# A change to a kernel

A Trainium2 kernel in raw Bass. Each change is traced through the code before it is run; then its result is given, and at the end why.

## The inputs

From the reference program:

~~~python
kernel_name = 'mk_prb_d1_jaxref_r8_00d929'
~~~

The reference program's inputs, by name, type and shape:

~~~text
L0_attn_x: float32 [32, 256, 128]
L0_attn_Wq: float32 [128, 128]
L0_attn_bq: float32 [128]
L0_attn_Wk: float32 [128, 128]
L0_attn_bk: float32 [128]
L0_attn_Wv: float32 [128, 128]
L0_attn_bv: float32 [128]
L0_attn_Wm: float32 [128, 128]
L0_attn_bm: float32 [128]
L0_ffn_w_ln1: float32 [128]
L0_ffn_Wq: float32 [128, 1024]
L0_ffn_Wkva: float32 [128, 48]
L0_ffn_Wkvb: float32 [16, 512]
L0_ffn_Wo: float32 [1024, 128]
L0_ffn_w_ln2: float32 [128]
L0_ffn_Wgate: float32 [128, 8]
L0_ffn_expert_bias: float32 [8]
L0_ffn_Wg: float32 [8, 128, 64]
L0_ffn_Wu: float32 [8, 128, 64]
L0_ffn_Wd: float32 [8, 64, 128]
L0_ffn_sWg: float32 [1, 128, 64]
L0_ffn_sWu: float32 [1, 128, 64]
L0_ffn_sWd: float32 [1, 64, 128]
~~~

## The kernel

This version passes the check below. Parts that the changes do not touch are left out, as marked.

~~~python
from contextlib import ExitStack
import numpy as np
import concourse.bass as bass
from concourse import mybir
F32 = mybir.dt.float32
F32R = mybir.dt.float32r
BF16 = mybir.dt.bfloat16
ALU = mybir.AluOpType
ACT = mybir.ActivationFunctionType
AX = mybir.AxisListType
H = 16
D = 128
S = 256
# ... lines 14 to 19 stand in the diff
        self.e, self.had = e, {}
    def wait_ge(self, sem, value):
        if self.had.get(id(sem), 0) < value:
            self.had[id(sem)] = value
            self.e.wait_ge(sem, value)
def bc(ap, n):
    return ap.unsqueeze(1).broadcast_to([ap.shape[0], n, ap.shape[1]])
def bl(ap, n):
    return ap.unsqueeze(len(ap.shape)).broadcast_to([*ap.shape, n])
def build(nc, I, out, NB):
    with ExitStack() as ctx:
        def sb(name, shape, dt=F32):
            return ctx.enter_context(nc.sbuf_tensor(name, shape, dt))
        def sem(name):
            return ctx.enter_context(nc.semaphore(name))
        MX = ctx.enter_context(nc.psum_tensor("psm", [128, 2, 512], F32))
        EX = ctx.enter_context(nc.psum_tensor("pse", [128, 2, 512], F32))
# ... lines 37 to 44 stand in the diff
        same = sb("same", [32, S], F32R)
        ks2 = [sb(f"ks2{i}", [98, S], F32R) for i in range(2)]
        vA = [sb(f"vA{i}", [128, 2, H, 9]) for i in range(3)]
        vB = [sb(f"vB{i}", [128, 2, 17]) for i in range(3)]
        PTs = sb("PT", [128, 4, 2, 512])
        PT = [PTs[:, i] for i in range(4)]
        R0 = [sb(f"R0{i}", [128, H, 8]) for i in range(2)]
        R1 = [sb(f"R1{i}", [128, H, 4]) for i in range(2)]
        negm = [sb(f"negm{i}", [128, 32]) for i in range(2)]
        cA = sb("cA", [128, 2, 32], BF16)
        cB = sb("cB", [128, 2, 32], F32R)
# ... lines 56 to 58 left out
        cs4 = sb("cs4", [128, 3, S])
        kcs = sb("kcs", [96, 2, S])
# ... lines 61 to 79 left out
        pA = sb("pA", [128, 3, 2, S], BF16)
        tc_ = sb("tc_", [128, 2, 2, S])
        ts_ = sb("ts_", [128, 2, 2, S])
        fA, rA = ts_[:, 0], ts_[:, 1]
        pB = sb("pB", [128, 2, 3, 2, S], F32R)
        kt_ = sb("kt_", [96, 2, S])
        OT = [sb(f"OT{i}", [128, 512]) for i in range(2)]
        rden = [sb(f"rden{i}", [128, 16]) for i in range(2)]
        AT = sb("AT", [128, 2, 128])
        BT = sb("BT", [128, 2, 256])
# ... lines 90 to 93 left out
        x2 = sb("x2", [128, 512], F32R)
        x2lo = sb("x2lo", [128, 512], F32R)
        hT = sb("hT", [128, 5, 512])
        th = [sb(f"th{i}", [128, 512]) for i in range(2)]
        cbs = [sb(f"cbs{i}", [128, 512]) for i in range(2)]
        st = sb("st", [128, 8, 6])
        mv = sb("mv", [128, 8, 2])
        sm = sb("sm", [128, 8, 16])
        rt = sb("rt", [128, 12, 4, 8])
        rs = sb("rs", [128, 12, 4])
# ... lines 104 to 110 stand in the diff
        d_aw, d_ar = ([sem(f"d_a{n}{i}") for i in range(2)] for n in "wr")
        d_a0 = sem("d_a0")
        d_bw = [sem(f"d_bw{i}") for i in range(2)]
        d_br = [[sem(f"d_br{i}{j}") for j in range(2)] for i in range(2)]
        d_mk = sem("d_mk")
        d_c = [sem(f"d_c{i}") for i in range(2)]
        d_o = [sem(f"d_o{i}") for i in range(2)]
        s_mx, s_mr, s_ex, s_pt, s_pv, s_ot = (sem(n) for n in ("s_mx", "s_mr", "s_ex", "s_pt", "s_pv", "s_ot"))
        s_sd = sem("s_sd")
        s_full, s_free = ([sem(f"s_{n}{i}") for i in range(3)] for n in ("full", "free"))
        s_rm, s_cc = sem("s_rm"), sem("s_cc")
        s_st1, s_pw1, s_st2, s_pw2, s_xn, s_xt = (sem(n) for n in ("s_st1", "s_pw1", "s_st2", "s_pw2", "s_xn", "s_xt"))
        s_pa0, s_ra, s_pa1, s_pa2 = (sem(n) for n in ("s_pa0", "s_ra", "s_pa1", "s_pa2"))
# ... lines 124 to 131 stand in the diff
        raw2 = BT[:, 0].rearrange("p (g r) -> p g r", g=4)
        raw3 = PTs[:, 2, 0].rearrange("p (g c) -> p g c", g=4)
        selw = OT[1][0:16].rearrange("p (f m) -> p f m", f=4)
        stage = pB[:].rearrange("p u k a t -> p (u k a t)").bitcast(F32)
        sqk, sx, skk = stage[:, 0:256], stage[:, 256:768], stage[:, 768:960]
        w1, w2 = cols[:, 2:3], cols[:, 3:4]
        TH = (0, 1, 3, 4, 2)
        WQK, WIDB, WX, WKK, WN, WMASK, WV = range(1, 8)
        WGU, WSEL, WD, WGW = 3, 4, 5, 6
        use, turns, ends = {}, [0] * 3, [(-99, 0)] * 3
# ... lines 142 to 159 left out
        def seeds(g):
            return 2 * (g // 3) + g % 3 // 2
        block = ctx.enter_context(nc.Block())
        @block.tensor
        def _(e):
            w = Seen(e)
            now = 0
            def mm(o, l, r, start, stop):
                return e.matmul(o, l, r, start=start, stop=stop, skip_group_check=True)
            def mm3(o, l, r, start, stop):
                mm(o, l[0], r[0], start, False)
                mm(o, l[0], r[1], False, False)
                return mm(o, l[1], r[0], False, stop)
# ... lines 173 to 191 stand in the diff
                keys, queries = slice(128 * kt, 128 * kt + 128), slice(32 * (q0 + i), 32 * (q0 + i) + 32)
                o = MX[:, i].rearrange("p (h q) -> p h q", h=H)
                if kt == q0 // 4:
                    mm(o, ksm[:, (q0 + i) % 4], qsB[s][:, :, queries], True, False)
                else:
                    mm(o, ks1[s][0:96, keys], qsB[s][0:96, :, queries], True, False)
                return mm(o, ks2[s][0:96, keys], qsB[s][0:96, :, queries], False, True)
            def max_unit(br, b, u):
                g = unit(br, b, u)
                if g >= 1:
# ... lines 202 to 210 stand in the diff
                    w.wait_ge(d_mk, 64)
                    w.wait_ge(s_ks, b + 1)
                    if u not in (2, 3):
                        w.wait_ge(s_km, 2 * b + 1 + u // 4)
                if br == 1:
# ... lines 216 to 226 stand in the diff
                if g == 0:
                    for i in range(2):
# ... lines 229 to 240 stand in the diff
                w.wait_ge(s_pt, 3 * n + 3)
                released(w, ("v", "k2")[br], b)
                w.wait_ge(s_sa, 1)
                if n:
                    w.wait_ge(s_ot, n)
                for u in range(3 * hh, 3 * hh + 3):
                    kt, qt, h0 = UNITS[u]
                    for i in range(8):
                        a, j = divmod(i, 4)
                        v = vA[b % 3][:, kt, h0 + i, :] if br == 0 else vB[b % 3][:, kt, :]
                        c = 256 * a + 128 * qt
                        t = mm(PV[32 * j:32 * j + (9, 17)[br], c:c + 128], v,
                               PT[unit(br, b, u) % 4][:, a, 128 * j:128 * j + 128], u == 3 * hh and a == 0, True)
                t.then_inc(s_pv, 1)
            def join_max(br, b):
                bk, f = claim(w, now, 0, "join", br, b)
                w.wait_ge(s_rm, 2 * b + br + 1)
                e.transpose(bk[:, 0:128], R0[br][:].rearrange("p h q -> p (h q)"), ident[:]).then_inc(f, 1)
            def norm(br, b, hh):
# ... lines 260 to 262 left out
                for qt in range(2):
                    for a in range(2):
                        c = 256 * qt + 128 * a
                        t = e.transpose(bk[:, c:c + 128], OT[n % 2][:, 256 * a + 128 * qt:256 * a + 128 * qt + 128], ident[:])
# ... lines 267 to 277 left out
            def prep_qk(b):
                bk, f = claim(w, now, 0, "qk", b)
                released(w, "x", b)
                w.wait_ge(s_wa, WQK)
                mm3(bk[:, 0:256], [wqk[:, u, 0:128] for u in range(2)], xnT, True, True)
                mm3(bk[:, 256:512], [wqk[:, u, 128:256] for u in range(2)], xnT, False, True).then_inc(f, 1)
            def prep_nope(b):
                bk, f = claim(w, now, 0.5, "np", b)
                w.wait_ge(s_wa, WN)
                mm3(bk[:, 0:256], [wqx[:, u, 0:128] for u in range(2)], h1T, True, True)
                mm3(bk[:, 256:512], [wqx[:, u, 128:256] for u in range(2)], h1T, False, True).then_inc(f, 1)
            def prep_v(b):
                bk, f = claim(w, now, 0, "v", b)
                w.wait_ge(s_wa, WV)
                wv = wvA[:].rearrange("p u c -> p (u c)")
                for i in range(2):
                    for x in range(2):
                        t = mm(bk[:, 256 * i:256 * i + 256], xnT[x][:, 128 * i:128 * i + 128], wv, i == 0 and x == 0, x == 1)
                t.then_inc(f, 1)
            def prep_rope(b, a):
                bk, f = claim(w, now, 0, "rope", a, b)
                w.wait_ge(s_wa, WX)
                mm3(bk[:, 0:256], [wqx[:, u, 256 + 128 * a:384 + 128 * a] for u in range(2)], h1T, True, True)
                mm3(bk[:, 256:512], [wqx[:, u, 512 + 128 * a:640 + 128 * a] for u in range(2)], h1T, False, True).then_inc(f, 1)
            def prep_kk(b):
                bk, f = claim(w, now, 0, "kk", b)
                w.wait_ge(s_wa, WKK)
# ... lines 305 to 312 left out
            def tail_in(b):
                bk, f = claim(w, now, 0, "ta", b)
                released(w, "norm", 1, b, 1)
                for qt in range(2):
                    t = e.transpose(bk[:, 128 * qt:128 * qt + 128], AT[:, qt, :], ident[:])
                t.then_inc(f, 1)
                bk, f = claim(w, now, 0, "tb", b)
                for a in range(2):
                    for qt in range(2):
                        c = 256 * a + 128 * qt
                        t = e.transpose(bk[:, c:c + 128], BT[:, qt, 128 * a:128 * a + 128], ident[:])
                t.then_inc(f, 1)
            def tail_out(b):
# ... lines 326 to 328 left out
                for qt in range(2):
                    mm(bk[:, 128 * qt:128 * qt + 128], aT[:, 128 * qt:128 * qt + 128], wmA[:], qt == 0, True)
                for qt in range(2):
                    mm(bk[:, 256 + 128 * qt:384 + 128 * qt], aT[:, 256 + 128 * qt:384 + 128 * qt], wvo[:, 0], False, False)
                    t = mm(bk[:, 256 + 128 * qt:384 + 128 * qt], aT[:, 512 + 128 * qt:640 + 128 * qt], wvo[:, 1], False, True)
# ... lines 334 to 341 left out
            def moe_gate(p):
                bk, f = claim(w, now, 0.5, "gate", p)
                released(w, "mx", p)
                w.wait_ge(s_wb, WGW)
                for i in range(4):
                    t = mm(bk[:, 8 * i:8 * i + 8], x2T[:, 128 * i:128 * i + 128], gw[:], i == 0, True)
# ... lines 348 to 355 left out
            def moe_sel(p, f):
                bk, s = claim(w, now, 0, "sel", f, p)
                released(w, "ct", p)
                w.wait_ge(s_wb, WSEL)
                mm(bk[:], selr[:, f, :], ct2[:], True, True).then_inc(s, 1)
            def moe_g(p, f):
                bk, s = claim(w, now, 0, "g", f, p)
                w.wait_ge(s_wb, WGU)
# ... lines 364 to 368 left out
            def moe_d(p, fs):
                if fs[0] == 4:
                    wd[0] = claim(w, now, 2, "wd", p)
                    w.wait_ge(s_wb, WD)
                bk, s = wd[0]
                for f in fs:
# ... lines 375 to 379 left out
                    t = mm(bk[:], wds[0:M, f, :], hT[0:M, f, :], f == 4, f == 3)
# ... lines 381 to 389 left out
            def setup_wn():
                bk, f = claim(w, now, 0, "wn")
                w.wait_ge(d_w[1], 96)
                for g in range(4):
                    t = mm(bk[:, 64 * g:64 * g + 64], raw[:, g, :], raw2[:, g, :], g == 0, g == 3)
                t.then_inc(f, 1)
            def setup_wvo():
# ... lines 397 to 399 left out
                for g in range(4):
                    t = mm(bk[:, 64 * g:64 * g + 64], raw3[:, g, :], raw2[:, g, :], g == 0, g == 3)
# ... lines 402 to 408 left out
            def setup_row():
                bk, f = claim(w, now, 1, "row")
                w.wait_ge(s_bv, 1)
                mm(bk[:, 0:128], sq[:, 0:128], wmA[:], True, True).then_inc(f, 1)
# ... lines 413 to 420 left out
            now = -26
            prep_rope(0, 1)
            prep_kk(0)
            for c in range(-1, NB + 3):
                n1, n2, q = c + 1, c + 2, c // 2 - 1
                even, odd = c % 2 == 0, c % 2 == 1
                p = q
                before, body, soon, soon3 = 1 <= c <= NB, 0 <= c < NB, c + 2 < NB, c + 3 < NB
                moe, done = 0 <= p < NB // 2, 1 <= p <= NB // 2
# ... lines 430 to 436 stand in the diff
                            setup_wvo()
                        if k == 3:
                            setup_wvt()
                        if k == 5:
                            setup_row()
                    if k == 1:
                        if soon:
                            prep_x(n2)
                        if odd and moe:
# ... lines 446 to 459 left out
                    if k == 6 and n1 < NB:
                        join_max(0, n1)
# ... lines 462 to 464 left out
                        if even and moe:
                            moe_g(p, 0)
                        if odd and moe:
                            moe_sel(p, 2)
                    if k == 10 and odd and moe:
                        moe_g(p, 3)
                    if k == 11:
                        if even and moe:
                            moe_g(p, 1)
# ... lines 474 to 479 stand in the diff
                        pv_half(1, c - 1, 1)
                    if k in (3, 6, 9) and body:
                        pv_half(*((0, c, 0), (0, c, 1), (1, c, 0))[k // 3 - 1])
                    if k == 0:
                        if body:
                            join_max(1, c)
                        if even and done:
                            moe_d(p - 1, (1,))
                    if k == 1 and even and done:
                        moe_d(p - 1, (2, 3))
                    if k == 2:
                        if soon:
                            prep_qk(n2)
                        if even and done:
                            moe_t(p - 1)
                    if k == 3 and n1 < NB:
                        prep_k2(n1)
# ... lines 497 to 530 left out
        def _(e):
# ... lines 532 to 538 left out
            def stats(b):
                c, o = slice(2 * (b % 6), 2 * (b % 6) + 2), 2 * (b % 4)
# ... lines 541 to 548 left out
            def stats2(b):
                c, o = slice(2 * (b % 6), 2 * (b % 6) + 2), 2 * (b % 4)
# ... lines 551 to 556 left out
            def prep_n(b):
                c = slice(2 * (b % 6), 2 * (b % 6) + 2)
                w.wait_ge(s_pw2, 1)
                step(e.tensor_tensor(sm[:, 5, c], sm[:, 1, c], sm[:, 4, c], ALU.mult))
                after()
                for i in range(2):
                    j = 2 * (b % 6) + i
                    e.tensor_scalar(xn[b % 4][:, i, :], xs[:, j, :], sm[:, 6, j:j + 1], sm[:, 1, j:j + 1], ALU.subtract, ALU.mult)
                    t = e.tensor_scalar(h1[:, i, :], xs[:, j, :], sm[:, 6, j:j + 1], sm[:, 5, j:j + 1], ALU.subtract, ALU.mult)
                t.then_inc(s_xn, 1)
            def prep_xlo(b):
                bk, f = arrived(w, "x", b)
                w.wait_ge(s_xt, b + 1)
                e.tensor_tensor(xs2[:, 1], bk[:], xs2[:, 0].bitcast(F32), ALU.subtract).then_inc(f, 1)
# ... lines 571 to 577 stand in the diff
                e.tensor_copy(pA[:, 1], rA[:]).then_inc(s_pa1, 1)
            def prep_blo(b):
                bk, f = arrived(w, "np", b)
                w.wait_ge(s_pb0, b + 1)
                e.tensor_tensor(pB[:, 1, 0], bk[:].rearrange("p (a t) -> p a t", a=2), pB[:, 0, 0].bitcast(F32), ALU.subtract).then_inc(f, 1)
            def prep_rope(b, a):
                bk, f = arrived(w, "rope", a, b)
                bk3 = bk[:].rearrange("p (a t) -> p a t", a=2)
                w.wait_ge(d_w[2], 48)
                w.wait_ge(s_pa2, b + 1)
# ... lines 588 to 592 left out
            def prep_v(b):
# ... lines 594 to 596 left out
                v = bk[:].rearrange("p (i u h d) -> p i h d u", i=2, u=2, h=H)
# ... lines 598 to 612 left out
            def prep_ks(b):
                s = b % 2
                w.wait_ge(s_kt, b + 1)
                if b >= 2:
                    w.wait_ge(s_ex, unit(1, b - 2, 5) + 1)
                w.wait_ge(s_ksi, s + 1)
                step(e.tensor_copy(ks1[s][0:96, :], kt_[:, 0]))
                after()
                e.tensor_tensor(ks2[s][0:96, :], kt_[:, 0], ks1[s][0:96, :].bitcast(F32), ALU.subtract).then_inc(s_ks, 1)
            def max_unit(br, b, u):
# ... lines 623 to 629 stand in the diff
                w.wait_ge(s_mx, g + 1)
                if b >= 1:
                    arrived(w, "join", br, b - 1)
                e.tensor_reduce(red, MX[:].rearrange("p i (c q) -> p (i c) q", q=32), AX.X, ALU.max, apply_transpose=True).then_inc(s_mr, 1)
            def join_max(br, b):
                w.wait_ge(s_mr, unit(br, b, 5) + 1)
                e.tensor_tensor(R0[br][:, :, 4:8], R0[br][:, :, 4:8], R1[br][:], ALU.max).then_inc(s_rm, 1)
            def max_row(br, b):
# ... lines 638 to 644 stand in the diff
                after()
                hi = cc[:, 0] if br == 0 else cc[:, 0].bitcast(F32)
                e.tensor_tensor(cc[:, 1], negm[br][:], hi, ALU.subtract).then_inc(s_cc, 1)
            def norm(br, b, hh):
                o = (4 * b + 2 * br + hh) % 2
                d = (8, 16)[br]
                bk, f = arrived(w, "norm", br, b, hh)
                v = bk[:].rearrange("p (q h r) -> p q h r", q=2, h=8)
                rd = rden[o][:].rearrange("p (q h) -> p q h", q=2)
# ... lines 654 to 658 left out
                dst = (AT, BT)[br][:].rearrange("p q (h r) -> p q h r", r=d)[:, :, 8 * hh:8 * hh + 8, :]
                e.tensor_tensor(dst, v[:, :, :, 0:d], bl(rd, d), ALU.mult).then_inc(f, 1)
# ... lines 661 to 744 left out
                bk, f = arrived(w, "mt", p)
                w.wait_ge(s_z, 2 * p + 2)
                e.tensor_tensor(zz[p % 2][:], bk[:].rearrange("p (i c) -> p i c", i=4), zz[p % 2][:], ALU.add).then_inc(f, 1)
            def split(hi, lo, src):
                step(e.tensor_copy(hi, src))
                after()
                return e.tensor_tensor(lo, src, hi.bitcast(F32), ALU.subtract)
            def setup_qk():
                w.wait_ge(d_w[0], 64)
# ... lines 754 to 760 stand in the diff
                w.wait_ge(d_w[1], 96)
                step(e.tensor_scalar(sx, sx, w1, None, ALU.mult))
                after()
                split(wqx[:, 0, 256:768], wqx[:, 1, 256:768], sx).then_inc(s_wa, 1)
                step(e.tensor_scalar(skk, skk, w1, None, ALU.mult))
                after()
                split(wkk[:, 0], wkk[:, 1], skk).then_inc(s_wa, 1)
                bk, f = arrived(w, "wn")
                wn = OT[0][:, 0:256]
# ... lines 770 to 772 left out
                split(wqx[:, 0, 0:256], wqx[:, 1, 0:256], wn).then_inc(s_wa, 1)
                e.tensor_copy(maskb[:], th[0][:, 0:128]).then_inc(s_wa, 1)
                split(wvA[:, 0], wvA[:, 1], th[1][:, 0:128]).then_inc(s_wa, 1)
# ... lines 776 to 779 left out
            def setup_values():
# ... lines 781 to 783 left out
                e.memset(PV[:], 0.0).then_inc(s_sa, 1)
            def setup_experts(i):
# ... lines 786 to 790 left out
                split(m[:, 0], m[:, 1], v).then_inc(s_wb, 1)
            def setup_rest():
# ... lines 793 to 795 left out
                e.tensor_copy(selr[0:16], selw).then_inc(s_wb, 1)
                e.tensor_scalar(wds[:, 0:4, :], wds[:, 0:4, :], 0.5, None, ALU.mult)
                e.tensor_scalar(wds[0:64, 4, :], wds[0:64, 4, :], 0.5, None, ALU.mult).then_inc(s_wb, 1)
                e.tensor_scalar(gw[:], gw[:], w2, None, ALU.mult).then_inc(s_wb, 1)
# ... lines 800 to 809 left out
            setup_stack(0)
# ... lines 811 to 827 left out
            for c in range(-1, NB + 3):
                n1, n2, p = c + 1, c + 2, c // 2 - 1
                even, odd = c % 2 == 0, c % 2 == 1
                before, body, soon, soon3 = 1 <= c <= NB, 0 <= c < NB, c + 2 < NB, c + 3 < NB
                moe, done = 0 <= p < NB // 2, 1 <= p <= NB // 2
                for k in range(12):
# ... lines 834 to 838 left out
                    if k == 3 and even and done:
                        moe_out(p - 1)
                    if k == 4:
                        if before:
                            tail(c - 1)
                        if n1 < NB:
                            prep_k2(n1)
# ... lines 846 to 865 left out
                    if n1 < NB:
                        max_unit(br, n1, u)
                    if c == -1:
                        if k == 0:
                            setup_experts(0)
                        if k == 1:
                            setup_stack(1)
# ... lines 873 to 890 left out
                    if k == 2:
                        if n1 < NB:
                            prep_ks(n1)
# ... lines 894 to 903 left out
                    if k == 5:
                        if n1 < NB:
                            join_max(0, n1)
                        if soon:
                            prep_rope(n2, 0)
                    if k == 6:
                        if even and moe:
                            moe_ms(p)
                        if n1 < NB:
                            max_row(0, n1)
# ... lines 914 to 928 left out
                    if k == 11:
                        if n1 < NB:
                            join_max(1, n1)
# ... lines 932 to 935 left out
        def _(e):
            w = Seen(e)
            def prep_x(b):
# ... lines 939 to 942 left out
                e.activation(xs2[:, 0], bk[:], ACT.Copy).then_inc(s_xt, 1)
            def prep_qk(b):
# ... lines 945 to 947 left out
                e.activation(fA[:, 0, :], bk[:, 0:256], ACT.Identity, bias=cols[:, 0:1])
                e.activation(fA[:, 1, :], bk[:, 256:512], ACT.Identity, bias=cols[:, 1:2]).then_inc(f, 1)
            def prep_nope(b):
                bk, f = arrived(w, "np", b)
                if b >= 1:
                    w.wait_ge(d_bw[(b - 1) % 2], 16 * ((b - 1) // 2 + 1))
                e.activation(pB[:, 0, 0], bk[:].rearrange("p (a t) -> p a t", a=2), ACT.Copy).then_inc(s_pb0, 1)
            def prep_rot(b):
                w.wait_ge(s_tr, 2 * b + 2)
                e.activation(pB[:, 0, 1:3], tc_[:].rearrange("p a x t -> p x a t"), ACT.Copy).then_inc(s_pb1, 1)
            def exp_unit(br, b, u, row):
# ... lines 959 to 962 left out
                else:
                    w.wait_ge(s_wb, WGU)
                    arrived(w, "wv")
                e.activation(PT[g % 4], EX[:], ACT.Exp, scale=(8.0 ** -0.5, 0.125)[br]).then_inc(s_pt, 1)
                if row:
                    max_row(*row)
                if g % 3 and g + 1 < 12 * NB:
                    w.wait_ge(s_pt, g + 1)
                    for i in range(2):
                        e.activation(EX[:, i].rearrange("p (h q) -> p h q", h=4), bc(maskb[:], 4), ACT.Copy).then_inc(s_sd, 1)
            def evict(br, b, hh):
# ... lines 974 to 978 left out
                else:
                    w.wait_ge(s_wb, WSEL)
                e.activation(OT[n % 2][:], PV[:], ACT.Copy).then_inc(s_ot, 1)
            def tail(b):
# ... lines 983 to 985 left out
                    arrived(w, "to", b - 1)
                if b >= 2:
                    arrived(w, "gate", (b - 2) // 2)
                    w.wait_ge(s_xl, (b - 2) // 2 + 1)
                e.activation(aT[:, 0:256], bk[:, 0:256], ACT.Copy).then_inc(f, 1)
                bk, f = arrived(w, "tb", b)
                e.activation(aT[:, 256:768], bk[:], ACT.Copy).then_inc(f, 1)
            def max_row(br, b):
                s = b % 2
# ... lines 995 to 1006 stand in the diff
                    released(w, "mt", p - 1)
                released(w, "row")
                for i in range(2 * a, 2 * a + 2):
                    t = e.activation(sq[:, 128 * i:128 * i + 128], yy[:, i, :], ACT.Square, accum_out=rs[:, 0, i:i + 1])
                t.then_inc(s_sq, 1)
            def moe_x(p):
                bk, f = arrived(w, "mx", p)
                e.activation(x2T, bk[:], ACT.Copy).then_inc(f, 1)
            def moe_exp(p):
                w.wait_ge(s_dd, p + 1)
                e.activation(rt[:, 2], rt[:, 1], ACT.Exp).then_inc(s_ee, 1)
            def moe_c(p):
                bk, f = arrived(w, "ct", p)
                e.activation(ct2[0:16, :], bk[0:16, :], ACT.Copy).then_inc(f, 1)
            def moe_sel(p, f):
# ... lines 1022 to 1025 left out
                e.activation(cbs[f % 2][:], bk[:], ACT.Copy).then_inc(s, 1)
            def moe_th(p, f):
                M = 128 if f < 4 else 64
                bk, s = arrived(w, "g", f, p)
                if f >= 2:
                    if f < 4:
                        w.wait_ge(s_h, 4 * p + f - 1)
                    elif p >= 1:
                        arrived(w, "wd", p - 1)
                a = th[f % 2][:] if f < 4 else hT[0:64, 4, :]
                e.activation(a, bk[0:M, :], ACT.Tanh, scale=0.5).then_inc(s_th, 1)
# ... lines 1037 to 1046 stand in the diff
            prep_rot(0)
            for c in range(-1, NB + 3):
                n1, n2, p = c + 1, c + 2, c // 2 - 1
                even, odd = c % 2 == 0, c % 2 == 1
                before, body, soon, soon3 = 1 <= c <= NB, 0 <= c < NB, c + 2 < NB, c + 3 < NB
                moe, done = 0 <= p < NB // 2, 1 <= p <= NB // 2
                for k in range(12):
                    br, u = divmod(k, 6)
                    if k == 1:
                        if soon:
                            prep_x(n2)
                        if odd and moe:
                            moe_c(p)
                    if k == 2:
                        if even and done:
                            moe_d(p - 1)
                        if before:
                            tail(c - 1)
                        if odd and moe:
                            moe_th(p, 4)
                    if k == 3 and soon:
# ... lines 1068 to 1075 stand in the diff
                        if even and moe:
                            moe_x(p)
                        if odd and moe:
                            moe_sel(p, 1)
                            moe_th(p, 2)
                    if k == 9:
                        if even and moe:
                            moe_th(p, 0)
                        if odd and moe:
                            moe_sel(p, 2)
# ... lines 1086 to 1094 left out
                    if body:
                        exp_unit(br, c, u, (1, c) if k == 2 else (0, n1) if k == 7 and n1 < NB else None)
                    if k == 0 and before:
                        evict(1, c - 1, 1)
                    if k == 7 and n1 < NB and not body:
                        max_row(0, n1)
# ... lines 1101 to 1107 left out
        def _(e):
# ... lines 1109 to 1114 left out
            def stats(b):
                c = slice(2 * (b % 6), 2 * (b % 6) + 2)
                w.wait_ge(s_half, 1)
                w.wait_ge(s_st1, b + 1)
                e.tensor_tensor(sm[:, 1, c], sm[:, 0, c], half[:, 0:2], ALU.pow).then_inc(s_pw1, 1)
            def stats2(b):
                c = slice(2 * (b % 6), 2 * (b % 6) + 2)
# ... lines 1122 to 1127 left out
            def prep_n(b):
                c = slice(2 * (b % 6), 2 * (b % 6) + 2)
# ... lines 1130 to 1139 left out
            def prep_r0(b):
# ... lines 1141 to 1143 left out
                e.tensor_tensor(rA[:], fA[:], pA[:, 0], ALU.subtract).then_inc(s_ra, 1)
            def prep_r1(b):
                w.wait_ge(s_pa1, b + 1)
                e.tensor_tensor(pA[:, 2], rA[:], pA[:, 1], ALU.subtract).then_inc(s_pa2, 1)
# ... lines 1148 to 1154 left out
            def prep_km(b, kt):
                w.wait_ge(s_ks, b + 1)
                if kt or b:
                    w.wait_ge(s_mx, unit(1, b, 1) + 1 if kt else unit(1, b - 1, 5) + 1)
                e.tensor_copy(ksm[0:96], bc(ks1[b % 2][0:96, 128 * kt:128 * kt + 128], 4)).then_inc(s_km, 1)
# ... lines 1160 to 1163 left out
                w.wait_ge(s_y, b + 1)
                step(e.tensor_tensor(z, z, y, ALU.add))
                released(w, "row")
                e.tensor_tensor(z, z, bc(crow[:], 2), ALU.add).then_inc(s_z, 1)
            def moe_x(p):
                w.wait_ge(s_ms, p + 1)
                step(e.tensor_tensor(rs[:, 2], rs[:, 1], half[:, 0:4], ALU.pow))
                e.tensor_tensor(th[0][:].rearrange("p (i c) -> p i c", i=4), yy[:], bl(rs[:, 2], 128), ALU.mult).then_inc(s_x2, 1)
            def moe_h(p, f):
# ... lines 1173 to 1191 stand in the diff
                before, soon, soon3 = 1 <= c <= NB, c + 2 < NB, c + 3 < NB
                moe, done = 0 <= p < NB // 2, 1 <= p <= NB // 2
                for k in range(12):
                    if k == 3 and soon:
                        prep_r0(n2)
                    if k in (4, 8) and n1 < NB:
                        prep_km(n1, k // 8)
                    if k == 4:
                        if before:
# ... lines 1201 to 1227 left out
        @block.sync
        def _(e):
            w = Seen(e)
            def load_x(c):
                j = c % 3
                if c >= 3:
                    w.wait_ge(s_z, 2 * c - 4)
                e.dma_start(xs[:, 4 * j:4 * j + 4, :], I["x"][512 * c:512 * c + 512, :].rearrange("(n p) c -> p n c", p=128)).then_inc(d_x[j], 16)
            def stack_a(b):
# ... lines 1237 to 1254 stand in the diff
                if b >= 2:
                    for hh in range(2):
                        w.wait_ge(d_br[s][hh], 112 * (b // 2))
                e.dma_start(scrB[s].rearrange("x p t -> p x t"), pB[:].bitcast(F32).rearrange("p u k a t -> p (u k a) t")).then_inc(d_bw[s], 16)
            def read_b(b, hh):
                s = b % 2
                w.wait_ge(d_bw[s], 16 * (b // 2 + 1))
                if b >= 2:
                    w.wait_ge(s_ex, unit(1, b - 2, 3 * hh + 2) + 1)
                e.dma_start(qsB[s][96:98, 8 * hh:8 * hh + 8, :].bitcast(F32), bc(same[0:2].bitcast(F32), 8)).then_inc(d_br[s][hh], 16)
                for x in range(2):
                    for kd in range(3):
                        r0 = 48 * x + 16 * kd
                        src = scrB[s][6 * x + 2 * kd + hh].rearrange("(r h) t -> r h t", r=16)
                        e.dma_start(qsB[s][r0:r0 + 16, 8 * hh:8 * hh + 8, :].bitcast(F32), src).then_inc(d_br[s][hh], 16)
# ... lines 1270 to 1273 left out
            for i, pairs in enumerate((
                    ((ident[:], I["ident"]), (cols[:], I["cols"]), (sqk[:, 0:128], I["Wq"]), (sqk[:, 128:256], I["Wk"])),
                    ((raw2, I["WkvbT"]), (raw, I["WnT"]), (sx, I["Wx"]), (skk, I["Wkk"]), (th[0][:, 0:128], I["mask"]),
# ... lines 1277 to 1288 left out
                for dst, src in pairs:
                    e.dma_start(dst, src).then_inc(d_w[i], 16)
            stack_a(0)
            w.wait_ge(s_mk, 1)
            for s in range(2):
                e.dma_start(qsB[s][98:128].bitcast(F32), bc(same[2:32].bitcast(F32), H)).then_inc(d_mk, 16)
# ... lines 1295 to 1297 left out
            for c in range(-1, NB + 3):
                n2, p = c + 2, c // 2 - 1
                even, soon, done = c % 2 == 0, c + 2 < NB, 1 <= p <= NB // 2
                for k in range(12):
                    if k == 3 and even and done:
# ... lines 1303 to 1305 left out
                    if k == 6 and even and c // 2 + 2 < NB // 2:
                        load_x(c // 2 + 2)
                    if k == 11 and soon:
                        stack_b(n2)
                        read_b(n2, 0)
                        read_b(n2, 1)
            w.wait_ge(d_o[0], 16 * (NB // 4))
            w.wait_ge(d_o[1], 16 * (NB // 4))
def layout(inputs):
# ... lines 1315 to 1321 stand in the diff
    a["cols"] = np.stack([f[A + "bq"][heads_last], f[A + "bk"][heads_last], f[B + "w_ln1"], f[B + "w_ln2"], f[A + "bv"]], axis=1)
    a["bm"] = f[A + "bm"].reshape(1, 128)
    wq = f[B + "Wq"].reshape(128, 16, 64)
    a["WnT"] = wq[:, :, 0:32].reshape(128, 4, 4, 32).transpose(2, 3, 1, 0).reshape(128, 4, 128)
    pairs = wq[:, :, 32:].reshape(128, 2, 8, 16, 2)
    a["Wx"] = pairs.transpose(0, 4, 1, 3, 2).reshape(128, 512)
    blocks = np.zeros((4, 32, 4, 4, 16), np.float32)
    for j in range(4):
        blocks[j, :, :, j, :] = f[B + "Wkvb"].reshape(16, 4, 4, 32)[:, :, j, :].transpose(2, 1, 0)
    a["WkvbT"] = blocks.reshape(128, 4, 64)
    a["WoN"] = f[B + "Wo"].reshape(4, 4, 64, 128)[:, :, 0:32, :].transpose(1, 2, 0, 3).reshape(128, 4, 128)
    kv = f[B + "Wkva"]
    lat, k0, k1 = kv[:, 0:16], kv[:, 16::2], kv[:, 17::2]
    a["Wkk"] = np.concatenate([lat, k0, k1] * 2 + [lat, k1, k0] * 2, axis=1)
    a["Wgate"] = f[B + "Wgate"]
    a["eb"] = f[B + "expert_bias"].reshape(1, 8)
    for n in ("Wg", "Wu", "Wd", "sWg", "sWu", "sWd"):
        a[n] = f[B + n]
    t = np.arange(256, dtype=np.float32)
    freqs = (np.float32(1.0) / np.float32(100000.0) ** (np.arange(0, 32, 2, dtype=np.float32) / np.float32(32))).astype(np.float32)
    ang = np.outer(t, freqs).astype(np.float32)
    cos, sin = np.cos(ang).T.astype(np.float32), np.sin(ang).T.astype(np.float32)
    a["cs"] = np.stack([np.repeat(cos, 8, axis=0), np.repeat(sin, 8, axis=0), -np.repeat(sin, 8, axis=0)], axis=1)
    one, zero = np.ones((16, 256), np.float32), np.zeros((16, 256), np.float32)
    a["kcs"] = np.stack([np.concatenate([one, cos, cos] * 2), np.concatenate([zero, -sin, sin] * 2)], axis=1)
    a["ident"] = np.eye(128, dtype=np.float32)
    a["mask"] = np.where(np.arange(128)[:, None] > np.arange(128)[None, :], np.float32(BIG), np.float32(0))
    r, k, j = np.arange(32)[:, None, None], np.arange(128)[None, None, :], np.arange(4)[None, :, None]
    a["above"] = np.where(k > 32 * j + r, np.float32(-2.0 ** 99), np.float32(0))
    a["same"] = (np.arange(32)[:, None] == np.arange(256)[None, :] % 32).astype(np.float32)
    a["pri"] = (8 - np.arange(8, dtype=np.float32)).reshape(1, 8)
    k, m = np.arange(16)[:, None, None], np.arange(128)[None, None, :]
    a["sel"] = (k % 8 == 2 * np.arange(4)[None, :, None] + m // 64).astype(np.float32)
    return {n: np.ascontiguousarray(v) for n, v in a.items()}
def kernel(**inputs):
# ... lines 1357 to 1360 left out
    for name, v in layout(inputs).items():
        arrays[f"in_{name}"] = v
        aps[name] = nc.dram_tensor(f"in_{name}", v.shape, mybir.dt.from_np(v.dtype), kind="ExternalInput").ap()
    n = arrays["in_x"].shape[0]
    o = nc.dram_tensor("out_0", (n, 128), F32, kind="ExternalOutput").ap()
    build(nc, aps, o, n // 256)
    r = _run(nc, [arrays], core_ids=[0])
    return r.results[0]["out_0"].reshape(inputs["L0_attn_x"].shape)
~~~

## The check

Each version is built for the chip and then run in the instruction-level simulator with its race detector on. The run must end, and the outputs must be finite and agree with the reference within bounds. A version can fail by a data race, a semaphore race, a deadlock, NaN or inf, wrong values, a read of memory that it has not written, or a refusal by the build. The simulator fills memory that was never written with NaN and refuses most reads of bytes that still belong to an earlier tile. The race detector takes semaphore waits and drains, with what follows from them, as order. Queue order serves between TensorE's matmuls and transposes, except in the row-tile case below; on another engine it does not order a compute instruction's write after an earlier compute instruction's read, whatever the distance. It also counts as data races, when nothing orders them, two engines on one PSUM bank and 32-partition quadrant, reads included; two matmuls from different row tiles of one tiling mode into one bank and quadrant; and two Pool instructions in which different Q7 cores both read or both write the same 16 partitions, the cores being counted from each operand's start partition. A wait on an engine's compute instruction covers its earlier compute instructions. Most reads of SBUF or PSUM bytes last written under another tensor's name are refused, padding included.

## Change 1, to the kernel above

~~~diff
--- before.py
+++ after.py
@@ -14,6 +14,7 @@
 EPS = 1e-5
 BIG = -1e30
 WIDE = [(0, 0), (0, 2), (0, 4), (0, 6), (1, 4), (1, 6)]
+RUNS = (((0, 0, 2), (2, 0, 1), (3, 0, 1), (4, 1, 2)), ((0, 0, 2), (2, 1, 2), (4, 0, 1), (5, 0, 1)))
 UNITS = [(kt, qt, 8 * hh) for hh in range(2) for kt, qt in ((0, 0), (0, 1), (1, 1))]
 class Seen:
     def __init__(self, e):
@@ -37,8 +38,8 @@
         PV = ctx.enter_context(nc.psum_tensor("psv", [128, 512], F32))
         MISC = [ctx.enter_context(nc.psum_tensor(f"ps{i}", [128, 512], F32)) for i in range(3)]
         xs = sb("xs", [128, 12, 128])
-        qsA = [sb(f"qsA{i}", [98, H, S], BF16) for i in range(2)]
-        ksA = [sb(f"ksA{i}", [98, H, S], BF16) for i in range(2)]
+        qsA = [sb(f"qsA{i}", [128, H // 2, S], BF16) for i in range(2)]
+        ksA = [sb(f"ksA{i}", [128, H // 2, S], BF16) for i in range(2)]
         qsB = [sb(f"qsB{i}", [128, H, S], F32R) for i in range(2)]
         ks1 = [sb(f"ks1{i}", [98, S], F32R) for i in range(2)]
         ksm = sb("ksm", [128, 4, 128], F32R)
@@ -104,7 +105,7 @@
         ct2 = sb("ct2", [128, 512], F32R)
         chi = sb("chi", [128, 4, 8], F32R)
         sq, dT = th[0], th[1]
-        scrA = [nc.dram_tensor(f"scrA{i}", (3, 2, 128, S), BF16).ap() for i in range(2)]
+        scrA = [nc.dram_tensor(f"scrA{i}", (2, 2, 24, 8, S), BF16).ap() for i in range(2)]
         scrB = [nc.dram_tensor(f"scrB{i}", (12, 128, S), F32).ap() for i in range(2)]
         d_x = [sem(f"d_x{i}") for i in range(3)]
         d_w = [sem(f"d_w{i}") for i in range(4)]
@@ -124,8 +125,8 @@
         s_pb0, s_tr, s_pb1, s_pb2, s_kt, s_ks, s_km, s_mk = (sem(n) for n in ("s_pb0", "s_tr", "s_pb1", "s_pb2", "s_kt", "s_ks", "s_km", "s_mk"))
         s_y, s_z, s_sq, s_ms, s_x2, s_xl = (sem(n) for n in ("s_y", "s_z", "s_sq", "s_ms", "s_x2", "s_xl"))
         s_dd, s_ee, s_cm, s_th, s_h = (sem(n) for n in ("s_dd", "s_ee", "s_cm", "s_th", "s_h"))
-        s_half, s_zq, s_zk, s_k1, s_ksi, s_wa, s_wn, s_wb, s_sa, s_sb = (
-            sem(n) for n in ("s_half", "s_zq", "s_zk", "s_k1", "s_ksi", "s_wa", "s_wn", "s_wb", "s_sa", "s_sb"))
+        s_half, s_k1, s_ksi, s_wa, s_wn, s_wb, s_sa, s_sb = (
+            sem(n) for n in ("s_half", "s_k1", "s_ksi", "s_wa", "s_wn", "s_wb", "s_sa", "s_sb"))
         s_bv = sem("s_bv")
         s_v, s_g = sem("s_v"), sem("s_g")
         raw = hT[:, 0].rearrange("p (g c) -> p g c", g=4)
@@ -173,19 +174,23 @@
             def mask(bk, i, start):
                 w.wait_ge(s_wa, WMASK)
                 return mm(bk[:, i].rearrange("p (h q) -> p h q", h=4), identb[:], bc(maskb[:], 4), start, True)
-            def scores(br, b, bk, u, i, K, start):
+            def scores(b, bk, u, i, K, start):
                 s = b % 2
                 kt, qt, h0 = UNITS[u]
                 keys, queries = slice(128 * kt, 128 * kt + 128), slice(128 * qt, 128 * qt + 128)
-                if br == 0:
-                    for j in range(4):
-                        h = h0 + 4 * i + j
-                        t = mm(bk[:, i, 128 * j:128 * j + 128], ksA[s][0:K, h, keys], qsA[s][0:K, h, queries], start and j == 0, True)
-                else:
-                    o = bk[:, i].rearrange("p (h q) -> p h q", h=4)
-                    r = qsB[s][0:K, h0 + 4 * i:h0 + 4 * i + 4, queries]
-                    mm(o, ks1[s][0:K, keys], r, start, False)
-                    t = mm(o, ks2[s][0:K, keys], r, False, True)
+                o = bk[:, i].rearrange("p (h q) -> p h q", h=4)
+                r = qsB[s][0:K, h0 + 4 * i:h0 + 4 * i + 4, queries]
+                mm(o, ks1[s][0:K, keys], r, start, False)
+                return mm(o, ks2[s][0:K, keys], r, False, True)
+            def pair_scores(b, bk, u, K, start):
+                s = b % 2
+                kt, qt, h0 = UNITS[u]
+                keys, queries = slice(128 * kt, 128 * kt + 128), slice(128 * qt, 128 * qt + 128)
+                for j in range(4):
+                    for i in range(2):
+                        rows = slice(64 * i, 64 * i + K)
+                        t = mm(bk[:, i, 128 * j:128 * j + 128], ksA[s][rows, h0 // 2 + j, keys], qsA[s][rows, h0 // 2 + j, queries],
+                               start and j == 0, True)
                 return t
             def wide_scores(b, u, i):
                 s, (kt, q0) = b % 2, WIDE[u]
@@ -202,9 +207,9 @@
                     w.wait_ge(s_mr, g)
                 if br == 0:
                     if b or u >= 3:
-                        w.wait_ge(d_ar[b % 2], 192 * (b // 2 + 1))
+                        w.wait_ge(d_ar[b % 2], 256 * (b // 2 + 1))
                     else:
-                        w.wait_ge(d_a0, 192)
+                        w.wait_ge(d_a0, 256)
                 else:
                     for hh in range(2):
                         w.wait_ge(d_br[b % 2][hh], 112 * (b // 2 + 1))
@@ -216,11 +221,11 @@
                     for i in range(2):
                         t = wide_scores(b, u, i)
                 else:
-                    for i in range(2):
-                        t = scores(br, b, MX, u, i, 96, True)
-                    if UNITS[u][0] == UNITS[u][1]:
+                    diagonal = UNITS[u][0] == UNITS[u][1]
+                    if diagonal:
                         for i in range(2):
-                            t = mask(MX, i, False)
+                            mask(MX, i, True)
+                    t = pair_scores(b, MX, u, 48, not diagonal)
                 t.then_inc(s_mx, 1)
             def exp_unit(br, b, u):
                 g = unit(br, b, u)
@@ -229,12 +234,17 @@
                         mask(EX, i, True)
                 else:
                     w.wait_ge(s_pt, g)
-                w.wait_ge(d_c[br], 32 * (b + 1))
+                w.wait_ge(d_c[br], (64, 32)[br] * (b + 1))
                 diagonal = UNITS[u][0] == UNITS[u][1]
-                for i in range(2):
+                if br == 0:
                     if diagonal and g:
-                        w.wait_ge(s_sd, 2 * seeds(g) - 1 + i)
-                    t = scores(br, b, EX, u, i, 98, not diagonal)
+                        w.wait_ge(s_sd, 2 * seeds(g))
+                    t = pair_scores(b, EX, u, 50, not diagonal)
+                else:
+                    for i in range(2):
+                        if diagonal:
+                            w.wait_ge(s_sd, 2 * seeds(g) - 1 + i)
+                        t = scores(b, EX, u, i, 98, not diagonal)
                 t.then_inc(s_ex, 1)
             def pv_half(br, b, hh):
                 n = 4 * b + 2 * br + hh
@@ -430,7 +440,7 @@
                 for k in range(12):
                     now = 12 * c + k
                     br, u = divmod(k, 6)
-                    if n1 < NB:
+                    if n1 < NB and br:
                         max_unit(br, n1, u)
                     if c == -1:
                         if k == 1:
@@ -474,6 +484,8 @@
                         if odd and moe:
                             moe_sel(p, 3)
                     now += 0.5
+                    if n1 < NB and not br:
+                        max_unit(br, n1, u)
                     if body:
                         exp_unit(br, c, u)
                     if k == 0 and before:
@@ -571,7 +583,7 @@
             def prep_a0(b):
                 released(w, "qk", b)
                 if b >= 1:
-                    w.wait_ge(d_aw[(b - 1) % 2], 16 * ((b - 1) // 2 + 1))
+                    w.wait_ge(d_aw[(b - 1) % 2], 64 * ((b - 1) // 2 + 1))
                 e.tensor_copy(pA[:, 0], fA[:]).then_inc(s_pa0, 1)
             def prep_a1(b):
                 w.wait_ge(s_ra, b + 1)
@@ -623,7 +635,7 @@
                 g = unit(br, b, u)
                 if br == 0:
                     kt, qt, h0 = UNITS[u]
-                    red = R0[0][:, h0:h0 + 8, 4 * qt:4 * qt + 4] if kt == 0 else R1[0][:, h0:h0 + 8, :]
+                    red = (R1 if kt else R0)[0][:].rearrange("p (i h) q -> p i h q", i=2)[:, :, h0 // 2:h0 // 2 + 4, 4 * (qt - kt):4 * (qt - kt) + 4]
                 else:
                     kt, q0 = WIDE[u]
                     red = (R1 if kt else R0)[1][:, :, q0 - 4 * kt:q0 - 4 * kt + 2].rearrange("p h q -> p q h")
@@ -638,7 +650,7 @@
                 bk, f = arrived(w, "join", br, b)
                 cc = (cA, cB)[br]
                 if b >= 1:
-                    w.wait_ge(d_c[br], 32 * b)
+                    w.wait_ge(d_c[br], (64, 32)[br] * b)
                 e.tensor_reduce(negm[br][:], bk[:, 0:128].rearrange("p (k q) -> p q k", k=4), AX.X, ALU.max, negate=True).then_inc(f, 1)
                 released(w, "join", br, b)
                 step(e.tensor_copy(cc[:, 0], negm[br][:]))
@@ -754,7 +766,6 @@
                 split(wqk[:, 0], wqk[:, 1], sqk).then_inc(s_wa, 1)
                 e.tensor_copy(identb[:], ident[:]).then_inc(s_wa, 1)
             def setup_stack(i):
-                e.memset(ksA[i][:], 0.0).then_inc(s_zk, 1)
                 e.memset(ks1[i][96:98, :].bitcast(F32), 1.0)
                 e.memset(ks2[i][96:98, :].bitcast(F32), 0.0).then_inc(s_ksi, 1)
             def setup_a():
@@ -995,12 +1006,14 @@
                 w.wait_ge(s_cc, 2 * b + br + 1)
                 if b >= 2:
                     w.wait_ge(s_ex, unit(br, b - 2, 5) + 1)
-                w.wait_ge(s_zq, s + 1)
                 for r in range(2):
-                    dst, src = (qsA, qsB)[br][s][96 + r:97 + r, :, :], (cA, cB)[br][:, r]
-                    if br:
-                        dst, src = dst.bitcast(F32), src.bitcast(F32)
-                    e.dma_start(dst.rearrange("o h (b c) -> o (h b) c", c=32), src).then_inc(d_c[br], 16)
+                    if br == 0:
+                        for i in range(2):
+                            dst = qsA[s][64 * i + 48 + r:64 * i + 49 + r, :, :].rearrange("o h (b c) -> o (h b) c", c=32)
+                            e.dma_start(dst, cA[64 * i:64 * i + 64, r]).then_inc(d_c[0], 16)
+                    else:
+                        dst = qsB[s][96 + r:97 + r, :, :].bitcast(F32).rearrange("o h (b c) -> o (h b) c", c=32)
+                        e.dma_start(dst, cB[:, r].bitcast(F32)).then_inc(d_c[1], 16)
             def moe_sq(p, a):
                 w.wait_ge(s_y, 2 * p + 2)
                 if p >= 1:
@@ -1037,10 +1050,6 @@
             def moe_d(p):
                 bk, f = arrived(w, "wd", p)
                 e.activation(dT[:], bk[:], ACT.Copy).then_inc(f, 1)
-            def setup_stack(i):
-                w.wait_ge(s_zk, i + 1)
-                e.activation(ksA[i][96:98, :, :], ksA[i][96:98, :, :], ACT.Copy, bias=1.0).then_inc(s_k1, 1)
-            setup_stack(0)
             prep_x(0)
             prep_qk(0)
             prep_nope(0)
@@ -1068,8 +1077,6 @@
                         prep_qk(n2)
                     if k == 4 and soon:
                         prep_nope(n2)
-                    if c == -1 and k == 4:
-                        setup_stack(1)
                     if k == 6 and odd and moe:
                         moe_sel(p, 0)
                     if k == 8:
@@ -1173,19 +1180,24 @@
                 released(w, "u", f, p)
                 released(w, "sel", f, p)
                 e.tensor_tensor(hT[:, f, :], th[f % 2][:], cbs[f % 2][:], ALU.mult).then_inc(s_h, 1)
+            def setup_ones(i):
+                for n, r in enumerate((32, 96)):
+                    e.memset(ksA[i][r:r + 32], 1.0).then_inc(s_k1, 1)
+                    w.wait_ge(s_k1, 2 * i + n + 1)
             e.memset(half[:], -0.5).then_inc(s_half, 1)
+            w.wait_ge(s_half, 1)
+            setup_ones(0)
+            setup_ones(1)
             stats(0)
             stats2(0)
             stats(1)
             stats2(1)
-            e.memset(qsA[0][:], 0.0).then_inc(s_zq, 1)
             prep_r0(0)
             prep_r1(0)
             prep_n(1)
             prep_rope(0, 0)
             prep_rope(0, 1)
             prep_rlo(0)
-            e.memset(qsA[1][:], 0.0).then_inc(s_zq, 1)
             for c in range(-1, NB + 3):
                 n1, n2, p = c + 1, c + 2, c // 2 - 1
                 even, odd = c % 2 == 0, c % 2 == 1
@@ -1237,18 +1249,20 @@
                 s = b % 2
                 w.wait_ge(s_pa2, b + 1)
                 if b >= 2:
-                    w.wait_ge(d_ar[s], 192 * (b // 2))
-                e.dma_start(scrA[s].rearrange("x q p t -> p (x q) t"), pA[:].rearrange("p x q t -> p (x q) t")).then_inc(d_aw[s], 16)
-                w.wait_ge(d_aw[s], 16 * (b // 2 + 1))
+                    w.wait_ge(d_ar[s], 256 * (b // 2))
+                for i in range(2):
+                    for q in range(2):
+                        e.dma_start(scrA[s][q, i].rearrange("(x d) h t -> (d h) x t", x=3), pA[64 * i:64 * i + 64, :, q]).then_inc(d_aw[s], 16)
+                w.wait_ge(d_aw[s], 64 * (b // 2 + 1))
                 if b >= 2:
                     w.wait_ge(s_ex, unit(0, b - 2, 5) + 1)
-                w.wait_ge(s_zq, s + 1)
-                w.wait_ge(s_k1, s + 1)
-                for h, n, done in ((0, 16, d_ar[s]),) if b else ((0, 8, d_a0), (8, 8, d_ar[0])):
-                    for q, dst, order in ((0, qsA[s], (0, 0, 0, 1, 1, 2)), (1, ksA[s], (0, 1, 2, 0, 1, 0))):
-                        for r, part in enumerate(order):
-                            e.dma_start(dst[8 * r:8 * r + 8, h:h + n, :],
-                                        scrA[s][part, q].rearrange("(d h) t -> d h t", d=8)[:, h:h + n, :]).then_inc(done, 16)
+                w.wait_ge(s_k1, 2 * s + 2)
+                for h, n, done in ((0, 8, d_ar[s]),) if b else ((0, 4, d_a0), (4, 4, d_ar[0])):
+                    for i in range(2):
+                        for q, dst in ((0, qsA[s]), (1, ksA[s])):
+                            for r, x, m in RUNS[q]:
+                                e.dma_start(dst[64 * i + 8 * r:64 * i + 8 * (r + m), h:h + n, :],
+                                            scrA[s][q, i, 8 * x:8 * (x + m), h:h + n, :]).then_inc(done, 16)
             def stack_b(b):
                 s = b % 2
                 w.wait_ge(s_pb2, b + 1)
@@ -1315,7 +1329,7 @@
     f = {k: np.asarray(v) for k, v in inputs.items()}
     A, B = "L0_attn_", "L0_ffn_"
     a = {"x": f[A + "x"].reshape(-1, 128)}
-    heads_last = np.arange(128).reshape(16, 8).T.reshape(-1)
+    heads_last = np.arange(128).reshape(2, 2, 4, 8).transpose(1, 3, 0, 2).reshape(-1)
     a["Wq"], a["Wk"] = f[A + "Wq"][:, heads_last], f[A + "Wk"][:, heads_last]
     for n in ("Wv", "Wm"):
         a[n] = f[A + n]
~~~

### Trace

1. Hunks in order.
- `RUNS`: new constant, runs (row block, first part, count) for q and k.
- `qsA`, `ksA`: `[98, H, S]` becomes `[128, H // 2, S]`.
- `scrA`: reshaped to `(2, 2, 24, 8, S)`.
- `s_zq`, `s_zk` dropped, `s_k1` kept.
- TensorE: `scores` serves branch 1 only; `pair_scores` is added for branch 0, on rows 0.. and 64.. into banks 0 and 1 of MX or EX.
- `max_unit`: `d_ar`/`d_a0` waits go 192 to 256; the mask comes first with start True.
- `exp_unit`: `d_c` 64 per block for branch 0; `s_sd` wait merged.
- Branch-0 `max_unit` moves to just before `exp_unit`.
- VectorE: `d_aw` wait 64, new `red` view, `d_c` wait 64, `ksA` memset removed.
- ScalarE: four row DMAs for branch 0, `s_zq` wait and `setup_stack` removed.
- GpSimd: `setup_ones` added, `qsA` memsets removed.
- Sync: `stack_a` rewritten. Host: `heads_last` permuted.

2. Head order. `reshape(2, 2, 4, 8).transpose(1, 3, 0, 2)` turns (hh, a, j, d) into (a, d, hh, j), so partition 64a + 8d + 4hh + j holds head 8hh + 4a + j. `pair_scores` puts slot `h0 // 2 + j` = 4hh + j of row half i into bank i, columns 128j. `pv_half` reads `PT[...][:, a, 128 * j:...]` with `vA[..., h0 + i, :]`, head 8hh + 4a + j. These agree, and `cols` uses the same permutation for the biases.

3. Scratch write. `scrA[s][q, i]` viewed as `(d h) x t` has shape [64, 3, 256]; the (d, h) strides are 8S and S, so they merge. The source `pA[64 * i:64 * i + 64, :, q]` is also [64, 3, 256]. Four DMAs give 64 per block, the value waited on by sync and by `prep_a0`.

4. Stack reads. q runs give parts 0,1,0,0,1,2; k runs give 0,1,1,2,0,0. Products are 00, 11, 01, 02, 10, 20, the same six as the old 00, 01, 02, 10, 11, 20. Rows reach 8·6 = 48. Count: 2 halves × 2 tensors × 4 runs = 16 DMAs = 256. For b = 0 each slot half posts 256, to `d_a0` and then to `d_ar[0]`; units 0 to 2 use slots 0 to 3, matching `(0, 4, d_a0)`. For b = 2 the wait is 512 on `d_ar[0]`, and the rewrite of `scrA` waits 256 first. Are the b = 0 reads counted on `d_a0` ordered before that rewrite? It needs `s_pa2` at 3; VectorE runs `max_unit(0, 0, 0)` before `prep_a0(2)`, and that unit's `s_mx` comes after TensorE waited `d_a0`.

5. Ones rows. GpSimd fills `ksA[i][32:64]` and `[96:128]`; DMA later overwrites 32..47 and 96..111, after `w.wait_ge(s_k1, 2 * s + 2)`. Rows 48, 49, 112, 113 stay 1.0. Does a Pool memset that starts at partition 32 share partitions with another core's write? The `half` memset does, but `w.wait_ge(s_half, 1)` separates it, and a wait on `s_k1` follows each memset, the last included. Values 1, 2, 3, 4 rise in program order.

6. Removed `qsA` zeroing. The max pass reads 48 rows per half, all DMA-written. The exp pass reads 50; rows 48 and 49 come from `max_row`, and `w.wait_ge(d_c[br], (64, 32)[br] * (b + 1))` precedes the read. No row from 50 up is read. The `s_zq` waits guarded only that zeroing, and no memset of `qsA` remains; reuse is held by `s_ex` for b >= 2.

7. Max rows. Bank i, block j, query block qb arrive in (i, j, qb) order; `red` is [128, 2, 4, 4] with the same order, 32 elements. For (kt, qt) = (0,1) the q offset is 4; for (1,1) it is 0 in R1. `join_max` merges R1 into q 4..7. The transpose puts (i, slot, q) on partition 64i + 8·slot + q, so `cA[64 * i:64 * i + 64, r]` is [64, 32] against a destination of 8·8 runs of 32. `red` has three free dimensions on the output; the Trainium skill describes operands as 4-D patterns, so this fits, though it gives no separate rule for the transposed reduce.

8. PSUM and row tiles. Row halves 0 and 64 use 64-row tiles with K = 48 or 50. The Trainium skill's PSUM page warns that different row tiles must not hit one bank at once. Here `bk[:, i, ...]` gives half 0 bank 0 and half 1 bank 1, in MX and EX alike. The mask and branch-1 matmuls use K of 96 or more, a different tiling mode, so queue order serves between them. The first `start and j == 0` per bank clears that bank only; on the diagonal in MX, and in EX's unit 0, the mask's start does so and every pair matmul adds. The increment sits on the last matmul; the skill's TensorE page says matmuls complete in program order, which covers half 0.

9. Exp seeds. A diagonal branch-0 unit waits `2 * seeds(g)`, covering both banks' ScalarE seed writes, and only if g > 0; unit 0 masks by matmul. The seed is not zero and needs set bits: EX's bits were set by earlier matmuls over all 512 columns. Branch 1 dropped `and g`, but its g is never 0.

10. Moved max unit. VectorE at step k waits `s_mx` in its own `max_unit`. Could a TensorE task now ahead of it at k = 0..5 wait for VectorE work after it? Printed ones: `prep_x(n2)` at k = 1, `setup_wvo`, `setup_wvt` and `setup_row` at c = -1. Who increments `s_bv`, and the bank claims, stand in lines left out. No printed pair closes a cycle. `join_max(0, n1)` at k = 6 still follows all six units.

11. `d_c` increments. Four DMAs give 64 per block; VectorE waits 64b before rewriting `cA`, so the next block's increments start after all earlier ones. `d_ar` batches are separated by the `s_ex` wait. SBUF shrinks: 4 KiB per partition for each of four tensors.

12. Weighing: every printed count, layout and guard agrees. The riskiest new access is the two row tiles writing concurrently; `bk[:, i, 128 * j:128 * j + 128]` keeps each in its own bank. Residual risk lies in the moved max unit against unseen lines and in the 4-D reduce output. The forecast is a pass.

Verdict before the run: it passes the check (chance of passing: 79 in 100).

### Result

The version passed the check. It also gave the right result on a Trainium2 chip.

## Why change 1 passed

A near version failed with a data race:

~~~text
RaceCondition: Serialization hazard (Pool instruction with Q7 core 2 writing SBUF partitions 32-47 then Pool instruction with Q7 core 0 writing SBUF partitions 32-47): the earlier instruction is Pool instruction #22 and engine Pool is only synchronized with Pool instructions through #21 when the current instruction issues; two Q7 cores both reading, or both writing, the same 16 SBUF partitions at the same time can corrupt data and hang the Pool engine (seen on trn2 hardware). Make the Pool engine wait for the earlier instruction's completion before it issues the current one.
Earlier instruction:
[cut]
~~~

From that version to this one:

~~~diff
--- before.py
+++ after.py
@@ -1186,9 +1186,11 @@
                     w.wait_ge(s_k1, 2 * i + n + 1)
             e.memset(half[:], -0.5).then_inc(s_half, 1)
+            w.wait_ge(s_half, 1)
+            setup_ones(0)
+            setup_ones(1)
             stats(0)
             stats2(0)
             stats(1)
             stats2(1)
-            setup_ones(0)
             prep_r0(0)
             prep_r1(0)
@@ -1197,5 +1199,4 @@
             prep_rope(0, 1)
             prep_rlo(0)
-            setup_ones(1)
             for c in range(-1, NB + 3):
                 n1, n2, p = c + 1, c + 2, c // 2 - 1
~~~

The riskiest place is `setup_ones`: its `e.memset(ksA[i][r:r + 32], 1.0)` starts at partition 32 or 96, so core 0 takes partitions 32-47 or 96-111. A Pool operand starting at 0 gives 32-47 to core 2. The rule comes from the message and the check: two different Q7 cores may not both write the same 16 partitions unless Pool waits for the earlier instruction's completion, or drains, between them. The Trainium skill agrees that consecutive Pool instructions are no barrier between cores.

In the passing version `w.wait_ge(s_half, 1)` completes the `half` memset before `setup_ones(0)`. Inside, `w.wait_ge(s_k1, 2 * i + n + 1)` follows every memset, with values 1, 2, 3, 4, so `stats(0)` also starts after the last one has finished.

The near version called `setup_ones(0)` directly after `stats2(1)` and `setup_ones(1)` directly after `prep_rlo(0)`. The printed `setup_ones` waits only after its own memset, so nothing printed made Pool wait for the instruction in front of the first one. The message says this: core 2 wrote 32-47 in instruction #22, then core 0 wrote 32-47, with Pool synchronised only through #21. The second is likely the r = 32 memset; the message does not name which call. Moving both calls behind the `s_half` wait removes that pair.

The trace in hindsight. Step 5 decided it: it asked whether a memset from partition 32 shares partitions with another core's write, named the `half` memset, and closed both sides with `w.wait_ge(s_half, 1)` and the wait after each memset. The near run is the same kind of fault with no wait printed in front of `setup_ones`; its earlier instruction is not the `half` memset, for which `stats(0)` had already waited. The pass settles, for the simulator, the moved `max_unit` of step 10, the 4-D reduce output of step 7 and the row tiles of step 8; the chip run also gave the right result. Steps 4 and 10 leaned partly on left-out lines: the `prep_a0(2)` call site, and the bank claims and `s_bv`. Step 9 used `unit`, whose body is left out.

To carry over. When a change adds a Pool instruction whose operand starts at a partition other than 0, work out which core takes each group of 16 partitions there and in the neighbouring Pool instructions, and find the Pool wait on each side of it.
